# A change to a kernel

A Trainium2 kernel in Tile. Each change is traced through the code before it is run; then its result is given, and at the end why.

## The reference

~~~python
import numpy as np
import jax
import jax.numpy as jnp
def _softmax(x, axis=-1):
    return jax.nn.softmax(x, axis=axis)
def _gelu(x):
    return jax.nn.gelu(x, approximate=True)
def _silu(x):
    return jax.nn.silu(x)
def _sigmoid(x):
    return jax.nn.sigmoid(x)
def _layernorm(x, axis=-1, eps=1e-05):
    m = jnp.mean(x, axis=axis, keepdims=True)
    v = jnp.var(x, axis=axis, keepdims=True)
    return (x - m) / jnp.sqrt(v + eps)
def _scatter_add(tgt, idx, src, axis=0):
    return tgt.at[idx].add(src)
def _segment_sum(src, seg, n):
    return jax.ops.segment_sum(src, seg, n)
kernel_name = 'mk_sandwich_d1_jaxref_r4_4b1031'
def setup_inputs(seed: int=0):
    np.random.seed(seed)
    _w = jnp.asarray
    def _L0_attn_setup():
        import jax, jax.numpy as jnp
        import numpy as np
        EPS = 1e-05
        key = jax.random.key(seed)
        ks = jax.random.split(key, 6)
        B, T, H = (4, 512, 512)
        scale = 2 ** (-2.5) * (6.0 / (H + H)) ** 0.5
        return {'hidden_states': jax.random.normal(ks[0], (B, T, H), dtype=jnp.float32), 'Wi': jax.random.normal(ks[1], (H, H), dtype=jnp.float32) * scale, 'Wf': jax.random.normal(ks[2], (H, H), dtype=jnp.float32) * scale, 'Wg': jax.random.normal(ks[3], (H, H), dtype=jnp.float32) * scale, 'Wo': jax.random.normal(ks[4], (H, H), dtype=jnp.float32) * scale, 'gnorm_w': jnp.ones((H,), dtype=jnp.float32)}
    _L0_attn_in = _L0_attn_setup()
    def _L0_ffn_setup():
        import jax, jax.numpy as jnp
        import numpy as np
        B, S, D, H = (4, 512, 512, 2048)
        def fwht(x):
            orig_shape = x.shape
            n = orig_shape[-1]
            x = x.reshape(-1, n)
            h = 1
            while h < n:
                xb = x.reshape(-1, n // (2 * h), 2, h)
                a = xb[:, :, 0, :]
                b = xb[:, :, 1, :]
                x = jnp.stack([a + b, a - b], axis=2).reshape(-1, n)
                h *= 2
            scale = jnp.asarray(1.0 / np.sqrt(n), dtype=x.dtype)
            return (x * scale).reshape(orig_shape)
        key = jax.random.key(seed)
        kx, k1, k2, k3 = jax.random.split(key, 4)
        x = jax.random.normal(kx, (B, S, D), dtype=jnp.float32)
        W1 = jax.random.normal(k1, (H, D), dtype=jnp.float32) * (1.0 / np.sqrt(D))
        W2 = jax.random.normal(k2, (D, H), dtype=jnp.float32) * (1.0 / np.sqrt(H))
        W3 = jax.random.normal(k3, (H, D), dtype=jnp.float32) * (1.0 / np.sqrt(D))
        return {'x': x, 'W1': W1, 'W2': W2, 'W3': W3}
    _L0_ffn_in = _L0_ffn_setup()
    _d = {'L0_attn_hidden_states': _L0_attn_in['hidden_states'], 'L0_attn_Wi': _L0_attn_in['Wi'], 'L0_attn_Wf': _L0_attn_in['Wf'], 'L0_attn_Wg': _L0_attn_in['Wg'], 'L0_attn_Wo': _L0_attn_in['Wo'], 'L0_attn_gnorm_w': _L0_attn_in['gnorm_w'], 'L0_ffn_W1': _L0_ffn_in['W1'], 'L0_ffn_W2': _L0_ffn_in['W2'], 'L0_ffn_W3': _L0_ffn_in['W3']}
    _x0 = _d['L0_attn_hidden_states']
    _d['L0_attn_hidden_states'] = jax.random.normal(jax.random.fold_in(jax.random.key(seed), 1), (4, 512, 512), dtype=_x0.dtype)
    del _x0
    return _d
def reference(L0_attn_hidden_states, L0_attn_Wi, L0_attn_Wf, L0_attn_Wg, L0_attn_Wo, L0_attn_gnorm_w, L0_ffn_W1, L0_ffn_W2, L0_ffn_W3):
    def _L0_attn_ref(hidden_states, Wi, Wf, Wg, Wo, gnorm_w):
        import jax, jax.numpy as jnp
        import numpy as np
        EPS = 1e-05
        i = jnp.einsum('bth,dh->btd', hidden_states, Wi)
        f = jnp.einsum('bth,dh->btd', hidden_states, Wf)
        g = jnp.einsum('bth,dh->btd', hidden_states, Wg)
        gate = jax.nn.sigmoid(f)
        v = jax.nn.silu(i) * (1.0 - gate)
        def combine(c1, c2):
            a1, b1 = c1
            a2, b2 = c2
            return (a1 * a2, a2 * b1 + b2)
        _, o = jax.lax.associative_scan(combine, (gate, v), axis=1)
        rms = o * jax.lax.rsqrt(jnp.mean(o * o, axis=-1, keepdims=True) + EPS)
        o = rms * gnorm_w * g * jax.nn.sigmoid(g)
        return jnp.einsum('btd,hd->bth', o, Wo)
    def _L0_ffn_ref(x, W1, W2, W3):
        import jax, jax.numpy as jnp
        import numpy as np
        B, S, D, H = (4, 512, 512, 2048)
        def fwht(x):
            orig_shape = x.shape
            n = orig_shape[-1]
            x = x.reshape(-1, n)
            h = 1
            while h < n:
                xb = x.reshape(-1, n // (2 * h), 2, h)
                a = xb[:, :, 0, :]
                b = xb[:, :, 1, :]
                x = jnp.stack([a + b, a - b], axis=2).reshape(-1, n)
                h *= 2
            scale = jnp.asarray(1.0 / np.sqrt(n), dtype=x.dtype)
            return (x * scale).reshape(orig_shape)
        up_gate = jnp.einsum('bsd,hd->bsh', x, W1)
        up_lin = jnp.einsum('bsd,hd->bsh', x, W3)
        hidden = jax.nn.silu(up_gate) * up_lin
        hidden = fwht(hidden)
        out = jnp.einsum('bsh,dh->bsd', hidden, W2)
        return out
    x = L0_attn_hidden_states
    x = x + _layernorm(_L0_attn_ref(_layernorm(x, axis=-1), L0_attn_Wi, L0_attn_Wf, L0_attn_Wg, L0_attn_Wo, L0_attn_gnorm_w), axis=-1)
    x = x + _layernorm(_L0_ffn_ref(_layernorm(x, axis=-1), L0_ffn_W1, L0_ffn_W2, L0_ffn_W3), axis=-1)
    return x
_drawn_inputs = setup_inputs
def setup_inputs(seed=0):
    import zlib
    import numpy as np
    out = dict(_drawn_inputs(seed))
    spreads = {'L0_attn_gnorm_w': (1.0, 0.2)}
    factors = {}
    for name, (base, spread) in spreads.items():
        noise = np.random.default_rng([zlib.crc32(name.encode()), seed]).standard_normal(out[name].shape)
        drawn = base * np.exp(spread * noise) if base else spread * noise
        out[name] = jnp.asarray(drawn.astype(out[name].dtype))
    for name, factor in factors.items():
        out[name] = (out[name] * factor).astype(out[name].dtype)
    return out
~~~

## The kernel

This version passes the check below.

~~~python
from collections import deque
from contextlib import ExitStack
from functools import partial
import concourse.bass as bass
import concourse.tile as tile
from concourse import mybir
from concourse.bass import ts
from concourse.masks import make_identity
from concourse._compat import with_exitstack
F32 = mybir.dt.float32
AF = mybir.ActivationFunctionType
ALU = mybir.AluOpType
P = 128
EPS = 1e-5
A11, A12, A21, A22, S1, S2, S4 = range(7)
S3 = A21
B11, B21, B22, B12, T1, T2, T4 = range(7)
T3 = B12
W2 = 0, 4, 5, 3, 6, 2, 1
ORDER = (
    ("P1", A11, B11, "X", True),
    ("P2", A12, B21, "Y", True),
    ("P6", S2, T2, "X", False),
    ("P5", S1, T1, "Z", True),
    ("P7", S3, T3, "X", False),
    ("P3", S4, B22, "Z", False),
    ("P4", A22, T4, "X", False),
)
@with_exitstack
def kernel_body(
    ctx: ExitStack,
    tc: tile.TileContext,
    x: bass.AP,
    wi: bass.AP,
    wf: bass.AP,
    wg: bass.AP,
    wo: bass.AP,
    gnorm: bass.AP,
    w1: bass.AP,
    w2: bass.AP,
    w3: bass.AP,
    had: bass.AP,
    out: bass.AP,
):
    nc = tc.nc
    B, T, D = x.shape
    FF = w1.shape[1]
    NT = T // P
    ND = D // P
    NF = FF // P
    NJ = NF // 2
    NU = NF // 2
    NS = 2
    H = T // 2
    URGENT, SOON = 400, 200
    assert B == 4 and T == 512 and D == 512
    const = ctx.enter_context(tc.tile_pool(name="const", bufs=1))
    xpool = ctx.enter_context(tc.tile_pool(name="x", bufs=3))
    stream = ctx.enter_context(tc.tile_pool(name="stream", bufs=5))
    stream2 = ctx.enter_context(tc.tile_pool(name="stream2", bufs=4))
    work = ctx.enter_context(tc.tile_pool(name="work", bufs=1))
    small = ctx.enter_context(tc.tile_pool(name="small", bufs=2))
    psum = ctx.enter_context(tc.tile_pool(name="psum", bufs=8, space=bass.MemoryType.PSUM))
    scratch = ctx.enter_context(
        tc.tile_pool(name="scratch", bufs=1, space=bass.MemoryType.DRAM)
    )
    ctx.enter_context(
        tc.manual_schedule(engines={mybir.EngineType.PE, mybir.EngineType.SP})
    )
    def bank(name):
        return psum.tile([P, 2, H], F32, tag="ps", name=name)
    fill = deque()
    def slot():
        if fill:
            make = fill.popleft()
            if make is not None:
                make()
    beside = {}
    acts = deque()
    scaled = deque()
    sums = deque()
    pace = {}
    FULL, SLOW, NONE = (
        {"P2": a, "P7": b, "P3": c}
        for a, b, c in ((1, 1, 3), (0, 1, 1), (0, 0, 0))
    )
    pace.update(FULL)
    def run(products, dense):
        pieces = {0: 1, 2: 1, 3: 1, 5: 1, 6: 1} if dense else {0: 1, 3: 2}
        for k, make in enumerate(products):
            make()
            for _ in range(min(pieces.get(k, 0), len(acts))):
                with behind("copy"):
                    acts.popleft()()
            for other in beside.pop(k, ()):
                other()
            if dense or k in (1, 3, 5, 6):
                slot()
    def flush():
        while fill:
            slot()
    xs = {}
    def load_x(b):
        xs[b] = xpool.tile([P, NT, D], F32, tag="x", name=f"x_{b}")
        for i in range(NT):
            eng = nc.scalar if b == 0 else nc.sync
            last = eng.dma_start(out=xs[b][:, i, :], in_=x[b, ts(i, P), :])
        return last
    saved = {}
    def combine_left(t, eng, steps=(0, 1)):
        if 0 in steps:
            eng.tensor_add(t[:, S1], t[:, A21], t[:, A22])
            eng.tensor_sub(t[:, S2], t[:, S1], t[:, A11])
        if 1 not in steps:
            return
        eng.tensor_sub(t[:, S3], t[:, A11], t[:, A21])
        return eng.tensor_sub(t[:, S4], t[:, A12], t[:, S2])
    def combine_right(t, eng):
        eng.tensor_sub(t[:, T1], t[:, B12], t[:, B11])
        read["T2"] = eng.tensor_sub(t[:, T2], t[:, B22], t[:, T1])
        eng.tensor_sub(t[:, T3], t[:, B22], t[:, B12])
        eng.tensor_sub(t[:, T4], t[:, B21], t[:, T2])
    def kept(key, t):
        name = "_".join(map(str, key))
        saved[key] = scratch.tile([P, 7, H], F32, tag=name, name=f"s_{name}")
        nc.gpsimd.dma_start(out=saved[key], in_=t)
    def stream_tile(key, b, pool=stream):
        return pool.tile([P, 7, H], F32, tag="w", name="_".join(map(str, (*key, b))))
    def again(key, b, pool=stream):
        t = stream_tile(key, b, pool)
        nc.sync.dma_start(out=t, in_=saved[key])
        return t
    def weight(src, name, m, b):
        key = name, m
        if key in saved:
            return again(key, b).rearrange("p s (c f) -> p s c f", c=2)
        t = stream_tile(key, b)
        half = src.shape[1] // 2
        for h in range(2):
            cols = slice(h * half + m * P, h * half + (m + 1) * P)
            nc.sync.dma_start(
                out=t[:, 2 * h : 2 * h + 2].rearrange("p k (c f) -> p (k c) f", c=2),
                in_=src[:, cols].rearrange("(p c) f -> p c f", p=P),
            )
        uncombined.append((key, t))
        return t.rearrange("p s (c f) -> p s c f", c=2)
    uncombined = []
    def combine_weights(n=None, steps=(0, 1)):
        for _ in range(len(uncombined) if n is None else n):
            key, t = uncombined.pop(0)
            read["combined"] = combine_left(t, nc.vector, steps)
            if 1 in steps:
                kept(key, t)
            else:
                uncombined.append((key, t))
    attn_w, ffn_w = {}, {}
    def load_attn_w(b, u):
        if u < 2:
            attn_w[b, u] = weight(wi, "wi", u, b), weight(wf, "wf", u, b)
        else:
            attn_w[b, u] = weight(wg, "wg", 0, b), weight(wg, "wg", 1, b)
    def load_ffn_w(b, m):
        ffn_w[b, m] = weight(w1, "w1", m, b), weight(w3, "w3", m, b)
    h_sb = const.tile([P, P], F32, tag="had", name="had")
    nc.sync.dma_start(out=h_sb, in_=had)
    gn_sb = const.tile([P, ND], F32, tag="gn", name="gn")
    def load_constants():
        nc.gpsimd.dma_start(out=gn_sb, in_=gnorm.rearrange("(c p) -> p c", p=P))
    ident = const.tile([P, P], F32, tag="ident", name="ident")
    make_identity(nc, ident)
    half_t = const.tile([P, 1], F32, tag="half", name="half")
    nc.vector.memset(half_t, 0.5)
    unused_t = const.tile([P, 1], F32, tag="unused", name="unused")
    power_t = const.tile([P, NT], F32, tag="power", name="power")
    nc.vector.memset(power_t, -0.5)
    ones_t = const.tile([P, 1], F32, tag="ones", name="ones")
    nc.vector.memset(ones_t, 1.0)
    read = {}
    def behind(what):
        return tc.issue_after(read[what].ins)
    def inverse_root(mv, eps, name):
        n = mv.shape[1]
        r = small.tile([P, n], F32, tag="rs", name=f"rs_{name}", bufs=8)
        if isinstance(eps, float):
            read["rs"] = nc.vector.tensor_scalar(r, mv[:, :, 1], eps, None, ALU.add)
        else:
            nc.vector.tensor_add(r, mv[:, :, 1], eps)
        read["power"] = nc.gpsimd.tensor_tensor(r, r, power_t[:, 0:n], ALU.pow)
        return r
    xns, xnd = {}, {}
    ON_TENSOR = ("a", 0), ("a", 1)
    def normalize_tiles(b, name, i0, n, later=False):
        if (name, b) not in xns:
            xns[name, b] = work.tile(
                [P, NT, D], F32, tag="wide", name=f"xn_{name}_{b}", bufs=3
            )
        t = xns[name, b]
        st = small.tile([P, n, 6], F32, tag=f"st{n}", name=f"st_{name}_{b}_{i0}")
        mv = small.tile([P, n, 2], F32, tag=f"mv{n}", name=f"mv_{name}_{b}_{i0}")
        for k in range(n):
            nc.vector.bn_stats(st[:, k, :], xs[b][:, i0 + k, :])
            nc.vector.bn_aggr(mv[:, k, :], st[:, k, :])
        r = inverse_root(mv, EPS, f"{name}_{b}_{i0}")
        nb = small.tile([P, n], F32, tag="nb", name=f"nb_{name}_{b}_{i0}", bufs=8)
        def bias():
            read["nb"] = nc.vector.scalar_tensor_tensor(
                nb, mv[:, :, 0], -1.0, r, ALU.mult, ALU.mult
            )
        if later != "bias":
            bias()
        def apply(tiles=range(n)):
            if later == "bias":
                bias()
            for k in tiles:
                x_t, to = xs[b][:, i0 + k, :], t[:, i0 + k, :]
                if (name, b) not in ON_TENSOR:
                    x_t = x_t.rearrange("p (i a c) -> p i c a", c=ND, a=32)
                    to = to.rearrange("p (i c a) -> p i c a", c=ND, a=32)
                read["xn"] = nc.scalar.activation(
                    to, x_t, AF.Identity, bias=nb[:, k : k + 1], scale=r[:, k : k + 1]
                )
            if (name, b) not in ON_TENSOR:
                if (name, b) not in xnd:
                    xnd[name, b] = scratch.tile(
                        [NT, P, D], F32, tag=f"xn_{name}_{b}", name=f"xnd_{name}_{b}"
                    )
                if tiles[-1] == n - 1:
                    nc.gpsimd.dma_start(
                        out=xnd[name, b][i0 : i0 + n].rearrange("t p d -> p t d"),
                        in_=t[:, i0 : i0 + n, :],
                    )
        if later:
            return apply
        apply()
    def normalize_first():
        for i in range(NT):
            with ExitStack() as order:
                if i:
                    order.enter_context(behind("rs" if i == 1 else "nb"))
                apply = normalize_tiles(0, "a", i, 1, "bias")
                if i == NT - 1:
                    return apply
                apply()
            read["xn", i] = read["xn"]
    class OutputNorm:
        def __init__(self, b, y, eps, name):
            self.b, self.y, self.eps, self.name = b, y, eps, name
            self.st = small.tile([P, NT, 2, 6], F32, tag="sto", name=f"st_{name}_{b}")
            self.mv = small.tile([P, NT, 2], F32, tag="mvo", name=f"mv_{name}_{b}")
        def quarter(self, i, j, tiles=(0, 1)):
            for t in tiles:
                nc.vector.bn_stats(
                    self.st[:, 2 * i + t, j, :], self.y[:, i, t, ts(j, H)]
                )
        def half(self, i, then, at_once=False):
            b, mv = self.b, self.mv[:, 2 * i : 2 * i + 2]
            eps = self.eps if isinstance(self.eps, float) else self.eps[b][:, 2 * i : 2 * i + 2]
            name = f"{self.name}_{b}_{i}"
            with tc.high_priority(offset=SOON * i):
                for t in range(2):
                    nc.vector.bn_aggr(mv[:, t, :], self.st[:, 2 * i + t])
                r = inverse_root(mv, eps, name)
                nm = small.tile([P, 2], F32, tag="nb", name=f"nm_{name}", bufs=8)
                self.last = nc.vector.tensor_scalar(nm, mv[:, :, 0], -1.0, None, ALU.mult)
            def residual(t):
                x_t = xs[b][:, 2 * i + t, :]
                nc.vector.scalar_tensor_tensor(
                    x_t, self.y[:, i, t, :], r[:, t : t + 1], x_t, ALU.mult, ALU.add
                )
            def piece(t):
                y_t = self.y[:, i, t, :]
                nc.scalar.activation(y_t, y_t, AF.Identity, bias=nm[:, t : t + 1])
                if at_once and t == 0:
                    return
                for k in range(2) if at_once else (t,):
                    then(partial(residual, k), k)
            for t in range(2):
                if at_once:
                    with tc.high_priority(offset=SOON * i):
                        piece(t)
                else:
                    acts.append(partial(piece, t))
    xts = {}
    def transposes(b, name):
        xn = xns.pop((name, b))
        xt = work.tile([P, 7, 2, H], F32, tag="xt", name=f"xt_{name}_{b}", bufs=2)
        xts[name, b] = xt
        pt = []
        def make(h):
            if h == 0:
                pt.extend(bank(f"pt_{name}_{b}_{c}") for c in range(ND))
            for i in range(2 * h, 2 * h + 2):
                for c in range(ND):
                    nc.tensor.transpose(pt[c][:, h, ts(i % 2, P)], xn[:, i, c::ND], ident)
            with tc.high_priority(offset=URGENT):
                for c in range(ND):
                    to = xt[:, (B11, B12)[h] if c < 2 else (B21, B22)[h], c % 2, :]
                    if c % 2 and (h == 0 or (name, b) == ("a", 0)):
                        read["first"] = nc.scalar.copy(to, pt[c][:, h, :])
                    else:
                        read["xt"] = nc.vector.tensor_copy(to, pt[c][:, h, :])
                if h:
                    combine_right(xt, nc.vector)
        return [partial(make, h) for h in range(2)]
    folds = {}
    def load_fold(b, name, tag="wide"):
        G = T // 64
        if tag == "ht":
            t = [
                work.tile([P, G, P], F32, tag=tag, name=f"fold_{name}_{b}_{h}", bufs=4)
                for h in range(2)
            ]
        else:
            both = work.tile([P, 2, G, P], F32, tag=tag, name=f"fold_{name}_{b}", bufs=3)
            t = [both[:, h] for h in range(2)]
        folds[name, b] = t
        rows = xnd[name, b].rearrange("t p d -> (t p) d")
        for h in range(2):
            for i in range(4):
                nc.sync.dma_start(
                    out=t[h][ts(i, 32)],
                    in_=rows[ts(h, H), ts(i, P)].rearrange("(g q) k -> q g k", q=32),
                )
    def transpose_fold(b, name):
        fold = folds.pop((name, b))
        xt = work.tile([P, 7, 2, H], F32, tag="xt", name=f"xt_{name}_{b}", bufs=2)
        xts[name, b] = xt
        def make(h):
            if h == 2:
                combine_right(xt, nc.vector)
                return
            for c in range(ND):
                to = xt[:, (B11, B12)[h] if c < 2 else (B21, B22)[h], c % 2]
                nc.vector.transpose(
                    to.rearrange("p (g q) -> p g q", q=32), fold[h][:, :, ts(c, 32)]
                )
        return [partial(make, h) for h in range(3)]
    def seven(name, multiply, quarter, done=None, add=False, by_tile=False):
        ps = {}
        def make(what, a, bb, which, first):
            if first:
                ps[which] = bank(f"{which}_{name}")
            multiply(ps[which], a, bb, first)
            split = by_tile and what == "P4"
            q = {"P1": (0, 0), "P5": (1, 1), "P6": (0, 1), "P2": (0, 0), "P7": (1, 1),
                 "P3": (0, 1), "P4": (1, 0)}[what]
            to = quarter(*q)
            with tc.high_priority(offset=URGENT):
                if split:
                    for t in range(2):
                        nc.vector.tensor_add(to[:, t], ps[which][:, t], to[:, t])
                        done(*q, t)
                elif what in ("P2", "P7", "P3") or add:
                    read[what] = nc.vector.tensor_add(to, ps[which], to)
                else:
                    read["copy"] = nc.scalar.copy(to, ps[which])
            if what in ("P2", "P7", "P3", "P4") and done is not None and not split:
                done(*q)
            if what in ("P2", "P7", "P3") and not by_tile:
                while scaled and scaled[0][0] == 0:
                    acts.append(scaled.popleft()[1])
                for entry in scaled:
                    entry[0] -= 1
                for _ in range(min(pace[what], len(sums))):
                    with tc.issue_after(read[what].ins):
                        sums.popleft()()
        return [partial(make, *step) for step in ORDER]
    def project(ws, xt, name, after, dense=False):
        d = work.tile([P, 2, 2, T], F32, tag="d", name=f"d_{name}", bufs=2)
        def multiply(ps, a, bb, first):
            for n, w in enumerate(ws):
                for c in range(2):
                    nc.tensor.matmul(
                        ps[:, n, :], w[:, a, c, :], xt[:, bb, c, :],
                        start=first and n == 0 and c == 0, stop=c == 1,
                        skip_group_check=True,
                    )
        def done(i, j):
            if (i, j) == (1, 0):
                after(d)
        run(seven(name, multiply, lambda i, j: d[:, :, i, ts(j, H)], done), dense)
    def into_left(t, a, b2, c=None):
        to = t[:, 0:4] if c is None else t[:, 0:4, c]
        nc.vector.tensor_mul(
            to.rearrange("p (t k) f -> p k t f", t=2),
            a.rearrange("p k (t f) -> p k t f", t=2),
            b2.rearrange("p k (t f) -> p k t f", t=2),
        )
    os_, ogs, ves = {}, {}, {}
    def attn_unit(b, u, dense=False):
        def gates(d):
            v, gate = d[:, 0], d[:, 1]
            nc.scalar.activation(gate, gate, AF.Tanh, scale=0.5)
            nc.scalar.activation(v, v, AF.Silu)
            nc.vector.scalar_tensor_tensor(v, gate, 1.0, v, ALU.subtract, ALU.mult)
            nc.scalar.activation(gate, gate, AF.Identity, bias=half_t, scale=0.5)
            if u == 0:
                os_[b] = work.tile([P, 2, 2, T], F32, tag="o", name=f"o_{b}")
            def scan(h):
                nc.vector.tensor_tensor_scan(
                    os_[b][:, u, h, :], gate[:, h, :], v[:, h, :], 0.0, ALU.mult, ALU.add
                )
            def second():
                with behind("P7"), tc.high_priority(offset=URGENT):
                    scan(1)
            scan(0)
            beside.setdefault(4, []).append(second)
        def output_gate(d):
            o = os_[b]
            og = work.tile([P, 7, 2, H], F32, tag="og", name=f"og_{b}")
            for m in range(2):
                nc.scalar.activation(d[:, m], d[:, m], AF.Silu)
                with tc.high_priority(offset=SOON if b == 1 else 0):
                    into_left(og, o[:, m], d[:, m], m)
            with tc.high_priority(offset=SOON if b == 1 else 0):
                combine_left(og, nc.vector)
            ogs[b] = og
            def square(m):
                nc.scalar.activation(o[:, m], o[:, m], AF.Square)
                if m:
                    nc.vector.tensor_add(o[:, 0], o[:, 0], o[:, 1])
                    nc.vector.tensor_add(o[:, 0, 0], o[:, 0, 0], o[:, 0, 1])
            acts.insert(1, partial(square, 1))
            acts.appendleft(partial(square, 0))
        project(
            attn_w.pop((b, u)), xts["a", b], f"a_{b}_{u}", gates if u < 2 else output_gate,
            dense,
        )
    def squares(b):
        o = os_.pop(b)
        ss = psum.tile([P, NT], F32, tag="ps", name=f"ss_{b}")
        for i in range(NT):
            nc.tensor.matmul(
                ss[:, i : i + 1], o[:, 0, 0, ts(i, P)], ones_t, start=True, stop=True
            )
        ves[b] = small.tile([P, NT], F32, tag="ve", name=f"ve_{b}")
        nc.vector.tensor_scalar(ves[b], ss, EPS / D, 4 * EPS * EPS, ALU.mult, ALU.add)
    wo_t = {}
    def attn_out(b):
        y = {}
        w = wo_t[0] if b < 3 else [again(("wo", c), b, stream2) for c in range(2)]
        def multiply(ps, a, bb, first):
            og = ogs[b]
            if not y:
                y[0] = work.tile([P, 2, 2, D], F32, tag="wide", name=f"y_{b}", bufs=3)
            for t in range(2):
                for c in range(2):
                    nc.tensor.matmul(
                        ps[:, t, :], og[:, a, c, ts(t, P)], w[c][:, bb, :],
                        start=first and t == 0 and c == 0, stop=c == 1,
                        skip_group_check=True,
                    )
        def done(i, j):
            with tc.high_priority(offset=SOON):
                if (i, j) == (0, 0):
                    y[1] = OutputNorm(b, y[0], ves, "y")
                sums.append(partial(y[1].quarter, i, j))
                def norm(residual, t):
                    sums.append(residual)
                    if t == 0:
                        return
                    def scales():
                        apply = normalize_tiles(b, "f", 2 * i, 2, True)
                        scaled.extend([1, partial(apply, range(t, t + 1))] for t in range(2))
                    sums.append(scales)
                if j == 1 - i:
                    sums.append(partial(y[1].half, i, norm))
        steps = seven(f"y_{b}", multiply, lambda i, j: y[0][:, i, :, ts(j, H)], done)
        return steps[:4] + [partial(squares, b)] + steps[4:]
    hts, outs = {}, {}
    def ffn_unit(b, m, dense=False):
        def hidden(d):
            nc.scalar.activation(d[:, 0], d[:, 0], AF.Silu)
            ht = work.tile([P, 7, H], F32, tag="ht", name=f"ht_{b}_{m}", bufs=4)
            into_left(ht, d[:, 0], d[:, 1])
            combine_left(ht, nc.vector)
            hts[b, m] = ht
        project(ffn_w.pop((b, m)), xts["f", b], f"f_{b}_{m}", hidden, dense)
    down_w = {}
    def load_down_w(b, part):
        for m in range(part * NS, (part + 1) * NS):
            down_w[b, m] = again(("w2", m), b, stream2)
    def ffn_out(b, part):
        ms = range(part * NS, (part + 1) * NS)
        w = {m: down_w.pop((b, m)) for m in ms}
        def multiply(ps, a, bb, first):
            if b not in outs:
                outs[b] = work.tile([P, 2, 2, D], F32, tag="wide", name=f"f_{b}", bufs=3)
            for t in range(2):
                for m in ms:
                    nc.tensor.matmul(
                        ps[:, t, :], hts[b, m][:, a, ts(t, P)], w[m][:, W2[bb], :],
                        start=first and t == 0 and m == ms[0], stop=m == ms[-1],
                        skip_group_check=True,
                    )
        norm = {}
        end = b == B - 1 and ms[-1] == NU - 1
        held = []
        def done(i, j, tile=None):
            if not norm:
                norm[0] = OutputNorm(b, outs[b], EPS, "f")
            def store(residual, t):
                if not end:
                    sums.append(residual)
                    if t:
                        sums.append(partial(stores, range(2 * i, 2 * i + 2)))
                    return
                held.append(residual)
                if len(held) == NT:
                    with tc.issue_after(norm[0].last.ins):
                        for make in held:
                            make()
                    stores(range(NT))
            def stores(tiles):
                for t in tiles:
                    if b < B - 1:
                        eng = nc.gpsimd
                    else:
                        eng = nc.scalar if t == NT - 2 else nc.sync
                    eng.dma_start(out=out[b, ts(t, P), :], in_=xs[b][:, t, :])
            if not end:
                sums.append(partial(norm[0].quarter, i, j))
                if j == 1 - i:
                    sums.append(partial(norm[0].half, i, store))
                return
            with tc.high_priority(offset=SOON * i):
                norm[0].quarter(i, j, (0, 1) if tile is None else (tile,))
            if j == 1 - i and tile != 0:
                norm[0].half(i, store, True)
        return seven(
            f"po_{b}_{part}", multiply, lambda i, j: outs[b][:, i, :, ts(j, H)],
            done if ms[-1] == NU - 1 else None, add=part > 0, by_tile=end,
        )
    def load_wo():
        w = [stream_tile(("wo", c), 0, stream2) for c in range(2)]
        for c in range(2):
            for k, blocks in enumerate(((B11, B12), (B21, B22))):
                row = (2 * k + c) * P
                nc.sync.dma_start(
                    out=w[c][:, blocks[0] : blocks[1] + 1 : blocks[1] - blocks[0]],
                    in_=wo[row : row + P].rearrange("p (n f) -> p n f", n=2),
                )
        return w
    def scale_wo(w, c):
        for k, blocks in enumerate(((B11, B12), (B21, B22))):
            t = w[c][:, blocks[0] : blocks[1] + 1 : blocks[1] - blocks[0]]
            g = gn_sb[:, 2 * k + c : 2 * k + c + 1]
            nc.scalar.activation(t, t, AF.Identity, scale=g)
    def combine_wo(w):
        for c in range(2):
            combine_right(w[c], nc.vector)
            kept(("wo", c), w[c])
    w2_h = scratch.tile([P, NF, D], F32, tag="w2h", name="w2_h")
    w2_rows = w2.rearrange("(r p) f -> p r f", p=P)
    w2_quarters = w2.rearrange("(r u l) f -> l r u f", u=2, l=P // 2)
    HALVES = 4
    w2_p = []
    def chunks(j):
        r = NU * (j // 4) + j // 2 % 2 + 4 * (j % 2)
        return slice(r, r + 3, 2)
    def load_w2(pieces):
        for j in pieces:
            if j in (4, 5):
                t = stream2.tile([P, 3, D], F32, tag="w", name=f"w2p_{j}")
            else:
                t = work.tile([P, 3, D], F32, tag="ht", name=f"w2p_{j}", bufs=4)
            if j >= HALVES:
                for b, r in enumerate((chunks(j).start, chunks(j).start + 2)):
                    nc.sync.dma_start(
                        out=t[ts(b, P // 2), 0:2, :], in_=w2_quarters[:, r, :, :]
                    )
            else:
                rows = w2_rows[:, chunks(j), :]
                for k in ((0, 1), (1, 2)) if j == 0 else ((0, 2),):
                    nc.sync.dma_start(
                        out=t[:, k[0] : k[1], :], in_=rows[:, k[0] : k[1], :]
                    )
            w2_p.append(t)
    def transform_high(j, k):
        p = psum.tile([P, D], F32, tag="ps", name=f"h_{j}_{k}")
        t = w2_p[j]
        nc.tensor.matmul(p, h_sb, t[:, k, :], start=True, stop=True)
        nc.scalar.mul(t[:, k, :], p, 1.0 / FF**0.5)
    def butterfly_u(j):
        t = w2_p[j]
        nc.vector.tensor_add(t[:, 2], t[:, 0], t[:, 1])
        nc.vector.tensor_sub(t[:, 0], t[:, 0], t[:, 1])
    def transform_quarters(j):
        ps = [psum.tile([P, D], F32, tag="ps", name=f"h_{j}_{b}") for b in range(2)]
        t, Q = w2_p[j], P // 2
        for b, u in ((0, 0), (1, 1), (0, 1), (1, 0)):
            nc.tensor.matmul(
                ps[b][ts(u, Q)], h_sb[ts(b, Q), 0:Q], t[ts(b, Q), 0 if u else 2, :],
                start=True, stop=True,
            )
        for b in range(2):
            nc.scalar.mul(t[:, b, :], ps[b], 1.0 / FF**0.5)
    def butterfly_a(g):
        x, y = w2_p[2 * g], w2_p[2 * g + 1]
        nc.vector.tensor_add(x[:, 2], x[:, 0], y[:, 0])
        nc.vector.tensor_sub(y[:, 0], x[:, 0], y[:, 0])
        nc.vector.tensor_add(x[:, 0], x[:, 1], y[:, 1])
        nc.vector.tensor_sub(y[:, 1], x[:, 1], y[:, 1])
    def butterfly_b(g):
        x, y = w2_p[2 * g], w2_p[2 * g + 1]
        nc.vector.tensor_add(x[:, 1], x[:, 2], x[:, 0])
        nc.vector.tensor_sub(x[:, 2], x[:, 2], x[:, 0])
        nc.vector.tensor_sub(y[:, 2], y[:, 0], y[:, 1])
        nc.vector.tensor_add(y[:, 1], y[:, 0], y[:, 1])
        for k, t in enumerate((x, y)):
            nc.gpsimd.dma_start(out=w2_h[:, chunks(2 * g + k), :], in_=t[:, 1:3])
    low_w = {}
    def load_low(p):
        ms = range(p * NS, (p + 1) * NS)
        if p == 1:
            pair = work.tile([P, NS, 7, H], F32, tag="og", name="w2_23")
            tiles = [pair[:, k] for k in range(NS)]
        else:
            tiles = [stream_tile(("w2", m), 0, stream2) for m in ms]
        for n, k in ((1, 4), (0, 0)):
            for m, t in zip(ms, tiles):
                nc.sync.dma_start(
                    out=t[:, k : k + 2].rearrange("p k f -> p (k f)"),
                    in_=w2_h[:, n * NU + m, :],
                )
        for m, t in zip(ms, tiles):
            down_w[0, m] = low_w[m] = t
    def low_pair(p):
        x, y = (low_w[m] for m in range(p * NS, (p + 1) * NS))
        for k, to in ((4, 2), (0, 4)):
            nc.vector.tensor_add(x[:, to : to + 2], x[:, k : k + 2], y[:, k : k + 2])
            nc.vector.tensor_sub(y[:, to : to + 2], x[:, k : k + 2], y[:, k : k + 2])
    def low_tile(m):
        t = low_w[m]
        nc.vector.tensor_add(t[:, W2[B11]], t[:, 4], t[:, 2])
        nc.vector.tensor_sub(t[:, 4:6], t[:, 4:6], t[:, 2:4])
        nc.vector.scalar_tensor_tensor(
            t[:, W2[T2]], t[:, 3], -2.0, t[:, W2[B11]], ALU.mult, ALU.add
        )
        nc.scalar.mul(t[:, W2[T3]], t[:, 3], -2.0)
        nc.vector.tensor_sub(t[:, W2[T4]], t[:, W2[B21]], t[:, W2[T2]])
        nc.vector.tensor_sub(t[:, W2[T1]], t[:, W2[B22]], t[:, W2[T2]])
        kept(("w2", m), t)
    def low_step(k, what, make, at):
        def step():
            with behind(what):
                make(at)
        beside.setdefault(k, []).append(step)
    def warm_up():
        p = psum.tile([P, P], F32, tag="ps", name="warm")
        for _ in range(12):
            nc.tensor.matmul(p, ident, ident, start=True, stop=True)
    def high(j0, j1):
        return [partial(transform_high, j, k) for j in range(j0, j1) for k in range(2)]
    quarters = [partial(transform_quarters, j) for j in range(HALVES, NJ)]
    load_w2(range(0, 1))
    with tc.issue_after(load_x(0).ins):
        nc.scalar.activation(unused_t, half_t, AF.Silu)
    load_w2(range(1, 2))
    load_attn_w(0, 0)
    load_w2(range(2, 4))
    load_attn_w(0, 1)
    load_x(1)
    load_attn_w(0, 2)
    wo_t[0] = load_wo()
    warm_up()
    with tc.high_priority():
        last_tile = normalize_first()
    first, second = transposes(0, "a")
    with behind(("xn", 1)):
        for make in high(0, 1):
            make()
    with behind(("xn", 2)):
        first()
    with tc.high_priority(), behind("first"), behind("xt"):
        last_tile()
    with behind("xn"):
        for make in high(1, 2):
            make()
    later = uncombined[2:]
    del uncombined[2:]
    with behind("xt"):
        combine_weights(2, (0,))
    with behind("power"):
        load_constants()
    def second_half():
        second()
        with behind("T2"):
            combine_weights(2, (1,))
        uncombined.extend(later)
    fill.extend([second_half] + high(2, HALVES) + [None] * 2)
    attn_unit(0, 0, True)
    with behind("P2"):
        combine_weights(2)
        nc.vector.tensor_scalar(gn_sb, gn_sb, -1.0, None, ALU.mult)
        butterfly_a(0)
        butterfly_b(0)
    attn_unit(0, 1)
    with behind("P3"):
        with tc.high_priority(offset=URGENT):
            combine_weights(2)
        with tc.high_priority(offset=SOON):
            apply = [normalize_tiles(1, "a", i, 2, True) for i in (0, 2)]
    load_attn_w(1, 0)
    load_w2(range(HALVES, NJ))
    def behind_copy(*makes):
        with behind("copy"):
            for make in makes:
                make()
    fill.extend(
        [None, partial(behind_copy, *apply)] + transposes(1, "a")
    )
    for k, c in ((0, 0), (2, 1)):
        beside.setdefault(k, []).append(
            partial(behind_copy, partial(scale_wo, wo_t[0], c))
        )
    attn_unit(0, 2)
    load_attn_w(1, 1)
    load_x(2)
    def beside_copies(b, places):
        with behind("P7"):
            late = [normalize_tiles(b, "a", i, 2, True) for i in (0, 2)]
        for t, place in enumerate(places):
            yield place, partial(behind_copy, partial(late[t // 2], range(t % 2, t % 2 + 1)))
    def transpose_beside(b, name, places=((1, "P2"), (4, "P7"), (6, "P3"))):
        def step(make, what):
            with behind(what), tc.high_priority(offset=SOON):
                make()
        for make, (k, what) in zip(transpose_fold(b, name), places):
            beside.setdefault(k, []).append(partial(step, make, what))
    fill.extend([None] * 3 + attn_out(0) + quarters)
    for k, what, make, at in (
        (1, "P2", combine_wo, wo_t[0]),
        (4, "P7", butterfly_a, 1), (5, "P3", butterfly_b, 1),
        (6, "P3", butterfly_u, 4), (6, "P3", butterfly_u, 5),
    ):
        low_step(k, what, make, at)
    attn_unit(1, 0, True)
    for j in (6, 7):
        low_step(1, "P2", butterfly_u, j)
    load_attn_w(1, 2)
    for k, step in beside_copies(2, range(NT)):
        beside.setdefault(k, []).append(step)
    attn_unit(1, 1, True)
    load_fold(2, "a", "ht")
    load_attn_w(2, 0)
    transpose_beside(2, "a")
    pace.update(SLOW)
    attn_unit(1, 2)
    pace.update(FULL)
    pace["P2"] = 0
    load_attn_w(2, 1)
    fill.extend([None] * 3 + attn_out(1))
    for k, what, make, g in (
        (4, "P7", butterfly_a, 2), (5, "P3", butterfly_b, 2), (6, "P3", butterfly_a, 3)
    ):
        low_step(k, what, make, g)
    attn_unit(2, 0, True)
    load_attn_w(2, 2)
    def fold_beside():
        load_fold(0, "f", "ht")
        transpose_beside(0, "f", ((6, "P3"), (7, "P2"), (8, "P7")))
    low_step(1, "P2", butterfly_b, 3)
    beside.setdefault(4, []).append(fold_beside)
    pace.update(FULL)
    attn_unit(2, 1, True)
    load_ffn_w(0, 0)
    load_low(0)
    for k, to in ((7, 1), (8, 4)):
        beside.setdefault(to, []).extend(beside.pop(k))
    pace.update(NONE)
    attn_unit(2, 2)
    pace.update(SLOW)
    with behind("P7"):
        with tc.high_priority(offset=SOON + 100):
            combine_weights(2, (0,))
        with tc.high_priority(offset=SOON):
            combine_weights(2, (1,))
    LOW = {1: (0, "combined", 0), 3: (1, "P2", 2), 5: (2, "P2", 2), 6: (3, "P2", 2)}
    NEXT = (1, "f"), (3, "a"), (3, "f")
    for b in range(B):
        last = b == B - 1
        late = {}
        for m in range(NU):
            if b == 0 and m == 3:
                load_low(1)
            if b == 0 and m == 5:
                load_low(2)
            if m + 1 < NU:
                load_ffn_w(b, m + 1)
            if b == 0 and m == 5:
                load_low(3)
            if b == 0 and m in LOW:
                p, what, k = LOW[m]
                low_step(k, what, low_pair, p)
                for t in range(NS):
                    low_step(k + 1 + t, what, low_tile, NS * p + t)
            if m == 0 and b in (0, 2):
                fill.extend([None] * (4 if b else 2) + attn_out(2 if b == 0 else 3))
            if m and m % NS == 0:
                if last and m == NU - NS:
                    fill.extend([None] * 8)
                fill.extend([None] + ffn_out(b, m // NS - 1))
            if b and m % NS == 1:
                load_down_w(b, m // NS)
            if b == 1 and m == 3:
                load_x(3)
            if b == 1 and m == 4:
                late = dict(beside_copies(3, ((4, 3), (4, 5), (5, 0), (5, 3))))
            for (unit, k), step in late.items():
                if unit == m:
                    beside.setdefault(k, []).append(step)
            if m == 6 and not last:
                load_fold(*NEXT[b])
            if m == NU - 1 and not last:
                transpose_beside(*NEXT[b])
            ffn_unit(b, m)
            pace.update(FULL)
            with behind("P7"), tc.high_priority(offset=SOON):
                combine_weights()
        tail = ffn_out(b, NU // NS - 1)
        if b == 1:
            load_attn_w(3, 0)
            fill.extend([None] + tail)
            for u in range(3):
                if u < 2:
                    load_attn_w(3, u + 1)
                else:
                    load_ffn_w(2, 0)
                    transpose_beside(2, "f")
                if u == 1:
                    load_fold(2, "f", "ht")
                attn_unit(3, u)
        elif not last:
            load_ffn_w(b + 1, 0)
            fill.extend([None] + tail)
        else:
            fill.extend(tail)
            flush()
def kernel(**inputs):
    import numpy as _np
    import concourse.bacc as _bacc
    from concourse.bass_utils import run_bass_kernel_spmd as _run
    had = _np.ones((1, 1), _np.float32)
    while had.shape[0] < P:
        had = _np.block([[had, had], [had, -had]])
    given = {"x": inputs["L0_attn_hidden_states"]}
    for name in ("Wi", "Wf", "Wg", "Wo"):
        given[name] = _np.asarray(inputs[f"L0_attn_{name}"]).T
    given["gnorm"] = inputs["L0_attn_gnorm_w"]
    for name in ("W1", "W2", "W3"):
        given[name] = _np.asarray(inputs[f"L0_ffn_{name}"]).T
    given["had"] = had
    nc = _bacc.Bacc("TRN2", target_bir_lowering=False, num_devices=1)
    arrays, args = {}, []
    for name, a in given.items():
        a = _np.ascontiguousarray(a)
        arrays[f"in_{name}_dram"] = a
        args.append(
            nc.dram_tensor(f"in_{name}_dram", a.shape, mybir.dt.from_np(a.dtype), kind="ExternalInput").ap()
        )
    shape = tuple(inputs["L0_attn_hidden_states"].shape)
    args.append(nc.dram_tensor("out_0_dram", shape, F32, kind="ExternalOutput").ap())
    with tile.TileContext(nc) as tc:
        kernel_body(tc, *args)
    r = _run(nc, [arrays], core_ids=[0])
    return r.results[0]["out_0_dram"]
~~~

## The check

Each version is built for the chip and then run in the instruction-level simulator with its race detector on. The run must end, and the outputs must be finite and agree with the reference within bounds. A version can fail by a data race, a semaphore race, a deadlock, NaN or inf, wrong values, a read of memory that it has not written, or a refusal by the build. The simulator fills memory that was never written with NaN and refuses most reads of bytes that still belong to an earlier tile. Tile gives a tile its slot at its first write; tiles of one tag take their slots in the order in which the code first writes them, while other ready work may be reordered; a deadlock over slots is found when the kernel is built.

## Change 1, to the kernel above

~~~diff
--- before.py
+++ after.py
@@ -728,7 +728,7 @@
                 make()
         for make, (k, what) in zip(transpose_fold(b, name), places):
             beside.setdefault(k, []).append(partial(step, make, what))
-    fill.extend([None] * 3 + attn_out(0) + quarters)
+    fill.extend([None] * 3 + attn_out(0) + quarters[-4:])
     for k, what, make, at in (
         (1, "P2", combine_wo, wo_t[0]),
         (4, "P7", butterfly_a, 1), (5, "P3", butterfly_b, 1),
@@ -738,6 +738,7 @@
     attn_unit(1, 0, True)
     for j in (6, 7):
         low_step(1, "P2", butterfly_u, j)
+    low_step(6, "P3", butterfly_a, 2)
     load_attn_w(1, 2)
     for k, step in beside_copies(2, range(NT)):
         beside.setdefault(k, []).append(step)
@@ -752,7 +753,7 @@
     load_attn_w(2, 1)
     fill.extend([None] * 3 + attn_out(1))
     for k, what, make, g in (
-        (4, "P7", butterfly_a, 2), (5, "P3", butterfly_b, 2), (6, "P3", butterfly_a, 3)
+        (4, "P7", butterfly_b, 2), (5, "P3", butterfly_a, 3), (6, "P3", butterfly_b, 3)
     ):
         low_step(k, what, make, g)
     attn_unit(2, 0, True)
@@ -760,7 +761,6 @@
     def fold_beside():
         load_fold(0, "f", "ht")
         transpose_beside(0, "f", ((6, "P3"), (7, "P2"), (8, "P7")))
-    low_step(1, "P2", butterfly_b, 3)
     beside.setdefault(4, []).append(fold_beside)
     pace.update(FULL)
     attn_unit(2, 1, True)
~~~

### Trace

1. Hunks in order.
 - `quarters` becomes `quarters[-4:]` in the fill list. It touches the "ps" banks and `w2_p[4..7]`.
 - New `low_step(6, "P3", butterfly_a, 2)` is registered between `attn_unit(1, 0, True)` and `attn_unit(1, 1, True)`. It touches `w2_p[4]` and `w2_p[5]` (tag "w" of stream2).
 - The steps for `attn_unit(2, 0, True)` change from a2, b2, a3 at keys 4, 5, 6 to b2, a3, b3. They touch `w2_p[4..7]` and DRAM `w2_h`.
 - `low_step(1, "P2", butterfly_b, 3)` before `attn_unit(2, 1, True)` is removed.

2. Does the slice drop a transform? `quarters` is built over `range(HALVES, NJ)`. FF=2048 gives NF=16 and NJ=8, and HALVES=4, so the list is j=4,5,6,7. Its length is 4 and `[-4:]` is the whole list, so the fill list keeps 3+8+4=15 entries (attn_out is 7 steps plus `squares`). The hunk changes nothing.

3. When does each quarter run? The fill state before it comes first.
 - The first list has 1+4+2=7 entries, and the dense `attn_unit(0, 0, True)` takes 7.
 - The next list has 1+1+2=4, and `attn_unit(0, 2)` takes 4 slots at k=1,3,5,6. The list is empty before the 15 entries.
 - `attn_unit(1, 0, True)` takes three None entries and P1, P2, P6, P5 of attn_out(0).
 - `attn_unit(1, 1, True)` takes squares, P7, P3, P4 at k=0..3, then quarters 4, 5, 6 at k=4, 5, 6.
 - `attn_unit(1, 2)` takes quarter 7 at k=1.

4. Does the new butterfly_a(2) see transformed data? In `run`, each k goes `make()`, acts, `beside.pop(k, ())`, then `slot()`. At k=6 the beside step precedes that k's slot, but quarters 4 and 5 ran in the slots of k=4 and k=5. Their last lines, `nc.scalar.mul(t[:, b, :], ps[b], ...)` for b=0,1, write chunks 0 and 1 of both tiles, which is all butterfly_a reads. Quarter 6, traced after it, is another tile. One trip earlier, at key 5, quarter 5 would have been missing; key 6 is just late enough.

5. butterfly_a(2) overwrites `x[:, 2]`, which held the butterfly_u sum. The readers of that sum are the u=0 matmuls of `transform_quarters(4)`, traced at k=4, so the write is ordered behind them by Tile's dependency on the tile. butterfly_u(4) and (5) ran at key 6 of unit (1,0); 6 and 7 run at key 1 of unit (1,1), before their quarters.

6. Is the key popped in the right unit, and does `read["P3"]` exist? The entry is added after unit (1,0) has finished, so unit (1,1) pops key 6. `transpose_beside(2, "a")`, which also uses key 6, is called after unit (1,1), so the two do not mix. attn_out(0)'s P3 sets `read["P3"]` at the k=2 slot, and the unit's own P3 resets it at k=5. Both are earlier DVE instructions, so the edge points backwards. The butterfly waits for ACT, ACT for quarter 5 on PE, and that quarter's matmuls need nothing from the butterfly: no cycle.

7. Unit (2,0): at key 4, butterfly_b(2) follows butterfly_a(2) by two units. It reads `x[:, 2]`, `x[:, 0]`, `y[:, 0]`, `y[:, 1]`, all written there. At key 5, butterfly_a(3) needs quarters 6 and 7, finished by unit (1,2) k=1. At key 6, butterfly_b(3) follows it on the same tiles, tracked as read after write. At key 5, `make()` has just set the unit's P3, so the edge is to an existing instruction.

8. Does the removed call leave group 3 unwritten? butterfly_b(3) now stands at key 6 of unit (2,0), once. All four groups are still stored: 0 after unit (0,0), 1 in unit (1,0), 2 and 3 in unit (2,0). `load_low(0)` is traced after unit (2,1), so every `w2_h` store precedes its first read in the trace and Tile's wait covers the DRAM tile.

9. Slots: "ht" first writes stay in the order w2p_0..3, w2p_6, w2p_7, the two parts of fold 2a, the two of fold 0f. Fold 0f needs earlier tiles freed; `fold_beside` runs at key 4 of unit (2,1), and butterfly_b(3)'s stores now come earlier than before. w2p_4 and w2p_5 are freed at key 4 of unit (2,0), before `load_low(0)` asks for stream2 slots. For these tiles, no later instruction has to release a slot for an earlier SP load.

10. Operands: the moved instructions are unchanged fp32 SBUF adds, subtracts and stores over 128 partitions from partition 0, so DVE inputs start in one quadrant. Nothing is allocated anew.

11. Weighing: the moves keep u, quarter, a, b in order for groups 2 and 3. The riskiest access is butterfly_a(2)'s read of `w2_p[5]`, closed by quarter 5 in the k=5 slot and by `beside` at k=6 coming after it. The forecast is a pass.

Verdict before the run: it passes the check (chance of passing: 95 in 100).

### Result

The version passed the check. It also gave the right result on a Trainium2 chip.

## Why change 1 passed

A near version produced NaN or inf:

~~~text
NonfiniteError: xnd_f_0_1019 has 32768 nan elements, 100%
~~~

From that version to this one:

~~~diff
--- before.py
+++ after.py
@@ -729,8 +729,5 @@
         for make, (k, what) in zip(transpose_fold(b, name), places):
             beside.setdefault(k, []).append(partial(step, make, what))
-    y_steps = attn_out(0)
-    fill.extend([None] * 3 + y_steps[:4])
-    fill.extend(quarters[-4:-3] + y_steps[4:6] + quarters[-3:-2] + y_steps[6:])
-    fill.extend(quarters[-2:])
+    fill.extend([None] * 3 + attn_out(0) + quarters[-4:])
     for k, what, make, at in (
         (1, "P2", combine_wo, wo_t[0]),
~~~

The likeliest break is not in the moved butterflies but in the pacing of block 0's norm. Its `xnd` stores are issued from `acts`, after `sums` and `scaled` have passed entries along, while `fold_beside` is fixed at key 4 of unit (2,1).

The line that holds is `fill.extend([None] * 3 + attn_out(0) + quarters[-4:])`. It puts P7, P3 and P4 of attn_out(0) in the slots of k=1, 2 and 3 of unit (1,1). Tracing the queues by hand, tiles 0 and 1 are stored at k=6 of unit (2,0), and tiles 2 and 3 at k=3 of unit (2,1), one product before the fold.

The near version put one quarter before `squares` and one between P7 and P3, so P7, P3 and P4 fell at k=2, 4 and 5. By the same hand trace, tiles 0 and 1 are then stored only at k=3 of unit (2,1), and tiles 2 and 3 are still in `scaled` at key 4. `load_fold(0, "f", "ht")` then reads unwritten DRAM.

The message fits: one fold load takes 256 rows by 128 columns, which is 32768 elements, and all are NaN. The h=1 loads cover exactly tiles 2 and 3. The rule comes from the code, that the store must be traced before the load, and from the check, that unwritten memory is NaN.

The trace in hindsight. The forecast was right. Steps 3 and 4 decided it: the quarters stay at k=4, 5, 6 of unit (1,1), and beside steps run before that k's slot, so the added butterfly reads transformed data.



The trace missed the tightest place. Step 3 lists the slots of attn_out(0) but follows only the quarters; `sums`, `scaled`, `acts` and `pace` are never run forward to `load_fold(0, "f", "ht")`. Step 11 therefore names `w2_p[5]` as riskiest, although the near version failed at `xnd_f_0`. Step 2, by showing the slice is the whole list, does imply that the pacing is the earlier kernel's.

The pass settles the slot question of step 9 and the ordering in steps 4 to 8, on the simulator and, for the result, on a chip.

To carry over. When work is inserted into or reordered in `fill`, run `sums`, `scaled` and `acts` forward product by product to the last store of each `xnd` tile, and check that it is traced before the `load_fold` that reads it.
